# A change to a kernel

A Trainium2 kernel in Tile. Each change is traced through the code before it is run; then its result is given, and at the end why.

## The inputs

From the reference program:

~~~python
kernel_name = 'mk_conv_preact_d2_conv_nhwc96_29db72'
~~~

The reference program's inputs, by name, type and shape:

~~~text
x: float32 [1, 64, 64, 96]
L0_conv_in_proj_w: float32 [96, 384]
L0_conv_conv_w: float32 [192, 1, 3, 3]
L0_conv_conv_b: float32 [192]
L0_conv_x_proj_w: float32 [192, 38]
L0_conv_dt_proj_w: float32 [6, 192]
L0_conv_dt_proj_b: float32 [192]
L0_conv_A_log: float32 [192, 16]
L0_conv_D_skip: float32 [192]
L0_conv_out_proj_w: float32 [192, 96]
L0_conv_ln_g: float32 [192]
L0_conv_ln_b: float32 [192]
L1_conv_W_in: float32 [384, 96]
L1_conv_conv_w: float32 [192, 3]
L1_conv_conv_b: float32 [192]
L1_conv_W_x: float32 [38, 192]
L1_conv_W_dt: float32 [192, 6]
L1_conv_b_dt: float32 [192]
L1_conv_A_log: float32 [192, 16]
L1_conv_D: float32 [192]
L1_conv_W_out: float32 [96, 192]
~~~

## The kernel

This version passes the check below. Parts that the changes do not touch are left out, as marked.

~~~python
from contextlib import ExitStack
import numpy as np
import concourse.bass as bass
import concourse.tile as tile
from concourse import mybir
from concourse._compat import with_exitstack
from concourse.masks import make_identity
F32 = mybir.dt.float32
BF16 = mybir.dt.bfloat16
AF = mybir.ActivationFunctionType
ALU = mybir.AluOpType
PSUM = bass.MemoryType.PSUM
DRAM = bass.MemoryType.DRAM
H = W = 64
L = H * W
C = 96
DI = 192
NS = 16
R = 6
E = R + 2 * NS
P = 128
HALF = DI - P
GRP = 3
NB = 512
NCH = L // NB
CH = 1024
NSC = L // CH
GN_EPS = 1e-5
# ... lines 29 to 36 stand in the diff
NVEC = ALOG + NS + NS // 2
def _log1p_coefficients(degree=9):
    cheb, poly = np.polynomial.chebyshev, np.polynomial.polynomial
    nodes = np.cos((np.arange(degree + 1) + 0.5) * np.pi / (degree + 1))
    at = (nodes + 1) / 2
    in_x = cheb.cheb2poly(cheb.chebfit(nodes, np.log1p(at) / at, degree))
    out = np.zeros(1)
    for a in in_x[::-1]:
        out = poly.polyadd(poly.polymul(out, [-1.0, 2.0]), [a])
    return [float(a) for a in out]
LOG1P = _log1p_coefficients()
WCLASS = ((0, 1, 160), (1, 2, 80), (2, 4, 56), (4, 16, 32))
DIRS = 4
WT = 192
WIN = WCLASS[0][2]
GONE = -105.0
def _log1p_quadratics(degree=8):
    cheb, poly = np.polynomial.chebyshev, np.polynomial.polynomial
    nodes = np.cos((np.arange(degree + 1) + 0.5) * np.pi / (degree + 1))
    at = (nodes + 1) / 2
# ... lines 57 to 64 left out
def free(ap, *dims, at=0):
    return bass.AP(ap.tensor, ap.offset + at, [list(ap.ap[0]), *(list(d) for d in dims)])
def window_classes(t):
    found, at = [], 0
    for lo, hi, steps in WCLASS:
        hi = min(hi, NS // (1 + t))
        found.append((lo, hi - lo, steps, at))
        at += (hi - lo) * DIRS * steps
    return found, at
def reverse(ap):
    part, (step, n) = ap.ap
    return bass.AP(ap.tensor, ap.offset + (n - 1) * step, [list(part), [-step, n]])
def group_norm_scale(nc, sb, ps, grp, stats, name):
    mv = sb.tile([C, 2], F32, name=f"mv_{name}")
    nc.vector.bn_aggr(mv, stats)
    mean, dev, rstd = (sb.tile([C, 1], F32, name=f"{x}_{name}") for x in ("mean", "dev", "rstd"))
    p0 = ps.tile([C, 1], F32, tag="gn", name=f"gn0_{name}")
    nc.tensor.matmul(p0, grp, mv[:, 0:1], start=True, stop=True)
    nc.vector.tensor_scalar(mean, p0, 1.0 / GRP, None, ALU.mult)
    nc.vector.tensor_sub(dev, mv[:, 0:1], mean)
    nc.vector.scalar_tensor_tensor(dev, dev, dev, mv[:, 1:2], ALU.mult, ALU.add)
    p1 = ps.tile([C, 1], F32, tag="gn", name=f"gn1_{name}")
    nc.tensor.matmul(p1, grp, dev, start=True, stop=True)
    nc.vector.tensor_scalar(rstd, p1, 1.0 / GRP, GN_EPS, ALU.mult, ALU.add)
    nc.scalar.activation(rstd, rstd, AF.Sqrt)
    nc.vector.reciprocal(rstd, rstd)
    return mean, rstd
def load_layer(nc, sb, vec, w_z, w_x, dt_w, w_out, name):
    lay = {}
    lay["vec"] = sb.tile([P, NVEC], F32, name=f"vec_{name}")
    nc.sync.dma_start(lay["vec"], vec)
    lay["A"] = sb.tile([P, NVEC - ALOG], F32, name=f"A_{name}")
    nc.scalar.activation(lay["A"], lay["vec"][:, ALOG:], AF.Exp)
    nc.vector.tensor_scalar(lay["A"], lay["A"], -1.0, None, ALU.mult)
    lay["w_z"] = sb.tile([C, 2, P], F32, name=f"wz_{name}")
    nc.scalar.dma_start(lay["w_z"], w_z)
    lay["dt_w"] = sb.tile([R, 2, P], F32, name=f"dtw_{name}")
    nc.scalar.dma_start(lay["dt_w"], dt_w)
    for key, src, n in (("w_x", w_x, E), ("w_out", w_out, C)):
        lay[key] = [
            sb.tile([P, n], F32, name=f"{key}0_{name}"),
            sb.tile([HALF, n], F32, name=f"{key}1_{name}"),
        ]
        nc.sync.dma_start(lay[key][0], src[0:P])
        nc.sync.dma_start(lay[key][1], src[P:DI])
# ... lines 110 to 142 stand in the diff
    nc.tensor.matmul(out, w[1], rhs1, start=False, stop=True)
def conv_in(nc, lay, u, sb, ps, w_in, conv_w, taps, shifted, dbl, name):
    wi = sb.tile([C, 2 * P], F32, name=f"wi_{name}")
    nc.sync.dma_start(wi, w_in)
    cw = sb.tile([C, taps, 2 * P], F32, name=f"cw_{name}")
    nc.scalar.dma_start(
        cw.rearrange("p k d -> p (k d)"),
        conv_w.rearrange("o k d -> o (k d)").to_broadcast([C, taps * 2 * P]),
    )
    for k in range(taps):
        nc.vector.tensor_mul(cw[:, k, :], cw[:, k, :], wi)
    for c in range(NCH):
        col = bass.ts(c, NB)
        for t in range(2):
            pc = ps.tile([P, NB], F32, tag="conv", bufs=3, name=f"pc_{name}_{c}_{t}")
            for k in range(taps):
                nc.tensor.matmul(
                    pc, cw[:, k, t * P : (t + 1) * P], shifted(c, k),
                    start=(k == 0), stop=(k == taps - 1),
                )
            nc.scalar.activation(
                u[:, t, col], pc, AF.Silu, bias=lay["vec"][:, CB + t : CB + t + 1]
            )
        pd = ps.tile([E, NB], F32, tag="dbl", bufs=2, name=f"pd_{name}_{c}")
        over_inner(nc, pd, lay["w_x"], u[:, 0, col], u[0:HALF, 1, col])
        nc.vector.tensor_copy(dbl[:, col], pd)
def make_dt(nc, tc, lay, t, dt, dbl_dram, name):
    bias = lay["vec"][:, DTB + t : DTB + t + 1]
    with tc.tile_pool(name=f"dt_{name}", bufs=2) as sb, tc.tile_pool(
        name=f"dtp_{name}", bufs=2, space=PSUM
    ) as ps:
        for c in range(NCH):
            col = bass.ts(c, NB)
            low = sb.tile([R, NB], F32, tag="low", name=f"low_{name}_{c}")
            nc.sync.dma_start(low, dbl_dram[0:R, col])
# ... lines 178 to 180 left out
            nc.scalar.activation(e, pv, AF.Abs, bias=bias)
            nc.scalar.activation(e, e, AF.Exp, scale=-1.0)
            nc.vector.tensor_scalar(dt[:, col], pv, bias, 0.0, ALU.add, ALU.max)
            p = sb.tile([P, NB], F32, tag="p", name=f"p_{name}_{c}")
            nc.vector.tensor_scalar(p, e, LOG1P[-1], None, ALU.mult)
            for a in LOG1P[-2::-1]:
                nc.vector.scalar_tensor_tensor(p, p, a, e, ALU.add, ALU.mult)
            nc.vector.tensor_add(dt[:, col], dt[:, col], p)
def load_states(nc, out, dbl_dram, first, states, c):
    share = P // len(states)
    for i, n in enumerate(states):
        row = dbl_dram[first + n : first + n + 1, bass.ts(c, CH)]
        nc.sync.dma_start(out[i * share : (i + 1) * share, :], row.to_broadcast([share, CH]))
def scan_tile(nc, lay, t, dt, w, gates, dbl_dram, fold, gate_bias, y, pools, name):
    units = UNITS[t]
    for ui, states in enumerate(units):
        a = lay["A"][:, A_COL[t] + ui : A_COL[t] + ui + 1]
        tag = f"{name}_{ui}"
        b, cc, da = [], [], []
        for c in range(NSC):
            b.append(pools["B"].tile([P, CH], F32, tag="B", name=f"B_{tag}_{c}"))
            load_states(nc, b[c], dbl_dram, R, states, c)
            cc.append(pools["C"].tile([P, CH], F32, tag="C", name=f"C_{tag}_{c}"))
            load_states(nc, cc[c], dbl_dram, R + NS, states, c)
            da.append(pools["dA"].tile([P, CH], F32, tag="dA", name=f"dA_{tag}_{c}"))
            nc.scalar.activation(da[c], dt[:, bass.ts(c, CH)], AF.Exp, scale=a)
        for gi, (backward, cum) in enumerate(gates):
            start = ui == 0 and gi == 0
            stop = ui == len(units) - 1 and gi == len(gates) - 1
            carry = 0.0
            for c in range(NSC)[:: -1 if backward else 1]:
                col = bass.ts(c, CH)
                if gi == 0:
                    nc.vector.tensor_mul(b[c], b[c], w[:, col])
                if cum is None:
                    f, into = b[c], b[c]
                else:
                    into = pools["g"].tile([P, CH], F32, tag="g", name=f"g_{tag}_{gi}_{c}")
                    nc.scalar.activation(into, cum[:, col], AF.Sigmoid, scale=a, bias=gate_bias)
                    nc.vector.tensor_mul(into, into, b[c])
                    f = into
                h = pools["h"].tile([P, CH], F32, tag="h", name=f"h_{tag}_{gi}_{c}")
                if backward:
                    nc.vector.tensor_tensor_scan(
                        reverse(h), reverse(da[c]), reverse(f), carry, ALU.mult, ALU.add
                    )
                    carry = h[:, 0:1]
                else:
                    nc.vector.tensor_tensor_scan(h, da[c], f, carry, ALU.mult, ALU.add)
                    carry = h[:, CH - 1 : CH]
                nc.vector.tensor_mul(into, h, cc[c])
                for k in range(CH // NB):
                    nc.tensor.matmul(
                        y[:, c * CH + k * NB : c * CH + (k + 1) * NB],
                        fold[t], into[:, bass.ts(k, NB)], start=start, stop=stop,
                    )
def layer0_front(nc, tc, out, keep, k, x, xT_dram, name):
# ... lines 238 to 240 left out
    with tc.tile_pool(name=f"front{name}", bufs=1) as sb, tc.tile_pool(
        name=f"frontp{name}", bufs=1, space=PSUM
    ) as ps:
# ... lines 244 to 252 left out
        stats = sb.tile([C, NCH, nc.vector.BN_STATS_DIM], F32, name=f"stats0{name}")
# ... lines 254 to 256 left out
                nc.tensor.transpose(pt[:, bass.ts(j, P)], xt[:, c * (NB // P) + j, :], k["ident"])
# ... lines 258 to 261 left out
        rows = NB // W
# ... lines 263 to 271 left out
def tap_weights(nc, sb, w_in, conv_w, taps, name):
    wi = sb.tile([C, 2 * P], F32, name=f"wi_{name}")
    nc.sync.dma_start(wi, w_in)
    cw = sb.tile([C, taps, 2 * P], F32, name=f"cw_{name}")
    nc.scalar.dma_start(
        cw.rearrange("p k d -> p (k d)"),
        conv_w.rearrange("o k d -> o (k d)").to_broadcast([C, taps * 2 * P]),
    )
    for j in range(taps):
        nc.vector.tensor_mul(cw[:, j, :], cw[:, j, :], wi)
    return cw
def softplus(nc, sb, dt, pv, bias, k, shape, name):
    e, acc, q = (sb.tile([P, *shape], F32, tag=f"sp{n}", name=f"sp{n}_{name}") for n in "eaq")
    nc.scalar.activation(e, pv, AF.Abs, bias=bias)
    nc.scalar.activation(e, e, AF.Exp, scale=-1.0)
    nc.scalar.activation(dt, pv, AF.Relu, bias=bias)
    of = e
    for i, (_, b) in enumerate(LOG1P_Q):
        if i:
            q = sb.tile([P, *shape], F32, tag="spq", name=f"spq_{name}_{i}")
        nc.scalar.activation(q, e, AF.Square, bias=k["quad"][:, i : i + 1])
        nc.vector.scalar_tensor_tensor(acc, q, b, of, ALU.add, ALU.mult)
        of = acc
    nc.vector.scalar_tensor_tensor(dt, acc, LOG1P_S, dt, ALU.mult, ALU.add)
def windows(nc, tc, k, lay, uw, keep, dram, flag):
# ... lines 297 to 300 left out
    with tc.tile_pool(name="win", bufs=1) as sb, tc.tile_pool(
        name="winp", bufs=1, space=PSUM
    ) as ps:
        dblw = sb.tile([E, DIRS, WT], F32, name="dblw")
        for h in range(2):
            pd = ps.tile([E, 2, WT], F32, tag="wp", bufs=2, name=f"pdw_{h}")
# ... lines 307 to 324 left out
        for t in range(2):
            found, n_col = classes[t]
            flat = {}
            for part, key in enumerate("BC"):
                flat[key] = sb.tile([P, n_col], F32, name=f"w{key}_{t}")
                for i in range(1 + t):
                    share = P // (1 + t)
# ... lines 332 to 336 left out
            bias = lay["vec"][:, DTB + t : DTB + t + 1]
# ... lines 338 to 351 left out
            da, g = (sb.tile([P, n_col], F32, tag=f"w{n}", name=f"w{n}_{t}") for n in ("da", "g"))
            ends = sb.tile([P, NS // (1 + t), DIRS], F32, name=f"ends_{t}")
            for func in (AF.Exp, AF.Sigmoid):
                for first, n, steps, at in found:
                    for i in range(n):
# ... lines 357 to 363 left out
                        else:
                            nc.scalar.activation(
                                free(g, *dims, at=at_i), cum[:, :, 0:steps], func,
                                scale=a, bias=k["gate_bias"],
# ... lines 368 to 379 left out
            nc.vector.tensor_mul(g, g, flat["B"])
            h = flat["B"]
            nc.vector.tensor_tensor_scan(h, da, g, 0.0, ALU.mult, ALU.add)
            nc.vector.tensor_mul(g, h, flat["C"])
# ... lines 384 to 397 left out
            if t == 1:
                both = y
# ... lines 400 to 415 left out
        nc.tensor.transpose(pf, worst, k["ident"])
# ... lines 417 to 420 left out
def add_windows(nc, v, ys):
    for t, y in enumerate(ys):
        at = t * L
        for d in range(DIRS):
            if d < 2:
                dims = ((-1, WT),) if d else ((1, WT),)
                src = free(y, (1, WT), at=d * WT)
            else:
                s = -1 if d == 3 else 1
                dims = (s, WT // H), (s * W, H)
                src = free(y, (H, WT // H), (1, H), at=d * WT)
            to = free(v, *dims, at=at + (L - 1 if d % 2 else 0))
            nc.vector.tensor_add(to, to, src)
def layer0_short(nc, tc, k, lay, x, w_in, conv_w, v, xT_dram, dram, keep, flag):
    with tc.tile_pool(name="a", bufs=1) as sb, tc.tile_pool(name="ap", bufs=1, space=PSUM) as ps:
        pad, norm = layer0_front(nc, tc, sb, keep, k, x, xT_dram, "")
        cw = tap_weights(nc, sb, w_in, conv_w, 9, "0")
        uw = sb.tile([P, 2, DIRS, WT], F32, name="uw")
        rows, side = NB // W, WT // H
        for t in range(2):
            bias = lay["vec"][:, CB + t : CB + t + 1]
# ... lines 442 to 455 left out
        for c in (0, NCH - 1, *range(1, NCH - 1)):
            col = bass.ts(c, NB)
            for t in range(2):
                pc = ps.tile([P, NB], F32, tag="conv", bufs=3, name=f"pc_0_{c}_{t}")
# ... lines 460 to 476 left out
def layer0_general(nc, tc, k, lay, x, w_in, conv_w, u, xT_dram, dram, keep):
    dbl_rows = dram.tile([E, L], F32, name="dbl_rows")
    dbl_cols = dram.tile([E, L], F32, name="dbl_cols")
    with tc.tile_pool(name="a", bufs=1) as sb, tc.tile_pool(name="ap", bufs=1, space=PSUM) as ps:
        pad, norm = layer0_front(nc, tc, sb, keep, k, x, xT_dram, "g")
        rows = NB // W
        dbl = sb.tile([E, L], F32, name="dbl0")
# ... lines 484 to 494 left out
    for t in range(2):
        with tc.tile_pool(name=f"seq{t}", bufs=5) as seq:
            def seq_tile(name):
                return seq.tile([P, L], F32, tag="seq", name=f"{name}_{t}")
            def cumulate(dt, name):
# ... lines 500 to 502 left out
                nc.vector.tensor_tensor_scan(
                    reverse(cb), one, reverse(dt), 0.0, ALU.mult, ALU.add
# ... lines 505 to 511 left out
            with ExitStack() as st:
                pools = {
                    k: st.enter_context(tc.tile_pool(name=f"{k}_{t}", bufs=n))
                    for k, n in (("B", 4), ("C", 4), ("dA", 4), ("g", 1), ("h", 2))
                }
                yp = st.enter_context(tc.tile_pool(name=f"y_{t}", bufs=1, space=PSUM))
                y = yp.tile([P, L], F32, tag="y", name=f"yr_{t}")
                scan_tile(nc, lay, t, dt, w, gates, dbl_rows, k["fold"], k["gate_bias"], y, pools, f"r{t}")
                dtc, wc = seq_tile("dtc"), seq_tile("wc")
                for to, of in ((dtc, dt), (wc, w)):
                    nc.scalar.copy(
                        to.rearrange("p (w h) -> p w h", h=H), of.rearrange("p (h w) -> p w h", w=W)
                    )
                for c in range(NCH):
                    col = bass.ts(c, NB)
                    nc.vector.scalar_tensor_tensor(
                        u[:, t, col], u[:, t, col], k["d4"][:, t : t + 1], y[:, col], ALU.mult, ALU.add
# ... lines 529 to 531 left out
                scan_tile(nc, lay, t, dtc, wc, gates, dbl_cols, k["fold"], k["gate_bias"], y, pools, f"c{t}")
                for c in range(NCH):
                    nw = NB // H
                    view = u[:, t, :].rearrange("p (h w) -> p w h", w=W)[:, bass.ts(c, nw), :]
                    nc.vector.tensor_add(
                        view, view, y[:, bass.ts(c, NB)].rearrange("p (w h) -> p w h", h=H)
                    )
    return norm
def layer0_out(nc, tc, k, lay, u, mean0, rstd0, xT_dram, x1, stats):
    with tc.tile_pool(name="e", bufs=2) as sb, tc.tile_pool(name="ep", bufs=2, space=PSUM) as ps:
        gsc = [lay["vec"][:, LNG + t : LNG + t + 1] for t in range(2)]
        bsc = [lay["vec"][:, LNB + t : LNB + t + 1] for t in range(2)]
        mones = k["mones"]
        for c in range(NCH):
            col = bass.ts(c, NB)
            pm = ps.tile([P, NB], F32, tag="pm", name=f"pm_{c}")
            over_inner(nc, pm, mones, u[:, 0, col], u[0:HALF, 1, col])
            sq = sb.tile([P, 2, NB], F32, tag="sq", name=f"sq_{c}")
            for t in range(2):
                nc.vector.tensor_sub(u[:, t, col], u[:, t, col], pm)
                nc.scalar.activation(sq[:, t, :], u[:, t, col], AF.Square)
            pq = ps.tile([P, NB], F32, tag="pq", name=f"pq_{c}")
            over_inner(nc, pq, mones, sq[:, 0, :], sq[0:HALF, 1, :])
            sd = sb.tile([P, NB], F32, tag="sd", name=f"sd_{c}")
            nc.scalar.activation(sd, pq, AF.Sqrt, bias=k["ln_eps"])
            nc.vector.reciprocal(sd, sd)
            for t in range(2):
                nc.vector.scalar_tensor_tensor(
                    u[:, t, col], u[:, t, col], gsc[t], sd, ALU.mult, ALU.mult
                )
        for c in range(NCH):
            col = bass.ts(c, NB)
            xc = sb.tile([C, NB], F32, tag="xc", name=f"xc_{c}")
            nc.sync.dma_start(xc, xT_dram[:, col])
            xn = sb.tile([C, NB], F32, tag="xn", name=f"xn_{c}")
            nc.vector.tensor_scalar(xn, xc, mean0, rstd0, ALU.subtract, ALU.mult)
            for t in range(2):
                pz = ps.tile([P, NB], F32, tag="pz", name=f"pz0_{c}_{t}")
                nc.tensor.matmul(pz, lay["w_z"][:, t, :], xn, start=True, stop=True)
                sz = sb.tile([P, NB], F32, tag="sz", name=f"sz0_{c}_{t}")
                nc.scalar.activation(sz, pz, AF.Silu)
                nc.vector.scalar_tensor_tensor(
                    u[:, t, col], u[:, t, col], bsc[t], sz, ALU.add, ALU.mult
                )
            po = ps.tile([C, NB], F32, tag="po", name=f"po0_{c}")
            over_inner(nc, po, lay["w_out"], u[:, 0, col], u[0:HALF, 1, col])
            nc.vector.tensor_add(x1[:, col], po, xc)
            nc.vector.bn_stats(stats[:, c, :], x1[:, col])
class Ordered:
    def __init__(self, of, tc, last=None):
        self.of, self.tc, self.engine, self.last = of, tc, last is not None, last or {}
    def __getattr__(self, name):
        it = getattr(self.of, name)
        if not self.engine:
            if name not in self.last:
                self.last[name] = Ordered(it, self.tc, {"": None})
            return self.last[name]
        if not callable(it):
            return it
        def call(*args, **kw):
            ins = it(*args, **kw)
            if self.last[""] is not None:
                self.tc.add_manual_dep(
                    ins.ins, self.last[""], mybir.DependencyInfo(
                        mybir.DependencyClass.NoSync, mybir.DependencyReason.DATA
                    ),
                    reason="program order",
                )
            self.last[""] = ins.ins.name
            return ins
# ... lines 602 to 759 stand in the diff
        nc.scalar.copy(parts[32:64, :], rest[32:64, :])
# ... lines 761 to 853 stand in the diff
                    "(k p) d -> p k d", p=P
                ),
                ob,
# ... lines 857 to 899 stand in the diff
                self.decay(s + 2)
            if s < n:
# ... lines 902 to 916 stand in the diff
    with ExitStack() as st:
        Layer1(nc, tc, st, k, lay, w_in, conv_w, x1, stats, c_dram, out, g).run()
@with_exitstack
def tile_kernel(
    ctx: ExitStack, tc: tile.TileContext, x, w_in0, w_z0, cw0, w_x0, dt_w0, w_out0, vec0,
    w_in1, w_z1, cw1, w_x1, dt_w1, w_out1, vec1, out,
):
    nc = tc.nc
    const = ctx.enter_context(tc.tile_pool(name="const", bufs=1))
    dram = ctx.enter_context(tc.tile_pool(name="dram", bufs=1, space=DRAM))
    k = {}
    k["ident"] = ident = const.tile([P, P], F32, name="ident")
    make_identity(nc, ident)
    both = const.tile([P, P], F32, name="both")
    nc.vector.tensor_copy(both, ident)
    nc.vector.tensor_add(both[:, 0:HALF], both[:, 0:HALF], ident[:, HALF:P])
    nc.vector.tensor_copy(both[:, HALF:P], both[:, 0:HALF])
    k["fold"] = (ident, both)
    k["grp"] = grp = const.tile([C, C], F32, name="grp")
    nc.gpsimd.memset(grp, 1.0)
    for sign, base in ((1, 0), (-1, GRP - 1)):
        nc.gpsimd.affine_select(
            out=grp, in_=grp, compare_op=ALU.is_ge, fill=0.0, base=base,
            pattern=[[-GRP * sign, C // GRP], [0, GRP]], channel_multiplier=sign,
        )
    k["ones"] = const.tile([P, P], F32, name="ones")
    nc.gpsimd.memset(k["ones"], 1.0)
    mones = const.tile([P, P], F32, name="mones")
    nc.gpsimd.memset(mones, 1.0 / DI)
    k["mones"] = (mones, mones[0:HALF, :])
    k["gate_bias"] = const.tile([P, 1], F32, name="gate_bias")
    nc.gpsimd.memset(k["gate_bias"], -float(np.log(np.float64(np.float32(1e-12)))))
    k["ln_eps"] = const.tile([P, 1], F32, name="ln_eps")
    nc.gpsimd.memset(k["ln_eps"], LN_EPS)
# ... lines 951 to 968 stand in the diff
    nc.gpsimd.memset(k["within"][:, :, 0:1], 0.0)
    lay0 = load_layer(nc, const, vec0, w_z0, w_x0, dt_w0, w_out0, "0")
    lay1 = load_layer1(nc, const, vec1, w_z1, w_x1, dt_w1, w_out1)
    k["d4"] = const.tile([P, 2], F32, name="d4")
    nc.vector.tensor_scalar(k["d4"], lay0["vec"][:, DSK : DSK + 2], 4.0, None, ALU.mult)
    xT_dram = dram.tile([C, L], F32, name="xT_dram")
    c_dram = dram.tile([NS, L], F32, name="c_dram")
    flag = const.tile([1, 1], mybir.dt.int32, name="flag")
    flag_dram = dram.tile([1, 1], mybir.dt.int32, name="flag_dram")
    def run(general):
        g = "g" if general else ""
        with tc.tile_pool(name=f"one{g}", bufs=1) as one:
            x1 = one.tile([C, L], F32, name=f"x1{g}")
            stats = one.tile([C, NCH, nc.vector.BN_STATS_DIM], F32, name=f"stats1{g}")
            with tc.tile_pool(name=f"res{g}", bufs=1) as res:
                u = res.tile([P, 2, L], F32, name=f"u{g}")
# ... lines 985 to 993 left out
                layer0_out(nc, tc, k, lay0, u, *norm, xT_dram, x1, stats)
            layer1(nc, tc, k, lay1, w_in1, cw1, x1, stats, c_dram, out, g)
# ... lines 996 to 1001 left out
def _vectors(conv_b, dt_b, d, g, b, a_log):
    columns = [_tiles(v).reshape(2, P).T for v in (conv_b, dt_b, d, g, b)]
    low, high = a_log[P:, : NS // 2], a_log[P:, NS // 2 :]
    return np.concatenate([*columns, a_log[:P], np.concatenate([low, high])], axis=1)
def kernel(**inputs):
    import concourse.bacc as _bacc
    from concourse.bass_utils import run_bass_kernel_spmd as _run
# ... lines 1009 to 1013 left out
    arrays = {
        "x": i["x"].reshape(L, C),
        "w_in0": _tiles(l0["in_proj_w"][:, :DI]),
        "w_z0": _tiles(l0["in_proj_w"][:, DI:]).reshape(C, 2, P),
        "cw0": _tiles(l0["conv_w"].reshape(DI, 9).T)[None],
        "w_x0": l0["x_proj_w"],
        "dt_w0": _tiles(l0["dt_proj_w"]).reshape(R, 2, P),
# ... lines 1021 to 1024 left out
        "w_in1": _tiles(w_in1[:, :DI]),
        "w_z1": _tiles(w_in1[:, DI:]).reshape(C, 2, P),
        "cw1": _tiles(l1["conv_w"].T)[None],
        "w_x1": l1["W_x"].T,
        "dt_w1": _tiles(l1["W_dt"].T).reshape(R, 2, P),
# ... lines 1030 to 1034 left out
    args = [
        nc.dram_tensor(f"in_{k}", v.shape, mybir.dt.from_np(v.dtype), kind="ExternalInput").ap()
        for k, v in arrays.items()
    ]
    args.append(nc.dram_tensor("out_0", (L, C), F32, kind="ExternalOutput").ap())
# ... lines 1040 to 1042 left out
    return r.results[0]["out_0"].reshape(i["x"].shape)
~~~

## The check

Each version is built for the chip and then run in the instruction-level simulator with its race detector on. The run must end, and the outputs must be finite and agree with the reference within bounds. A version can fail by a data race, a semaphore race, a deadlock, NaN or inf, wrong values, a read of memory that it has not written, or a refusal by the build. The simulator fills memory that was never written with NaN and refuses most reads of bytes that still belong to an earlier tile. Tile gives a tile its slot at its first write; tiles of one tag take their slots in the order in which the code first writes them, while other ready work may be reordered; a deadlock over slots is found when the kernel is built.

## Change 1, to the kernel above

~~~diff
--- before.py
+++ after.py
@@ -29,8 +29,9 @@
 LN_EPS = 1e-5
 UNITS = ([(n,) for n in range(NS)], [(n, n + NS // 2) for n in range(NS // 2)])
 A_COL = (0, NS)
-UNIT = len(UNITS[0]) + len(UNITS[1])
-CW = CH + NB
+NG, NJ = 3, NS // 2
+UNIT = NJ * NG
+CW = NG * NB
 B_ROWS, DT_ROW, C_ROW = 96, 96, 96 + R
 ROWS = C_ROW + NS
 CB, DTB, DSK, LNG, LNB, ALOG = 0, 2, 4, 6, 8, 10
@@ -110,33 +111,34 @@
     return lay
 def load_layer1(nc, sb, vec, w_z, w_x, dt_w, w_out):
     lay = {}
-    lay["vec"] = sb.tile([P, NVEC], F32, name="vec_1")
-    nc.sync.dma_start(lay["vec"], vec)
-    lay["A"] = sb.tile([P, NVEC - ALOG], F32, name="A_1")
-    nc.scalar.activation(lay["A"], lay["vec"][:, ALOG:], AF.Exp)
+    lay["vec"] = sb.tile([P, NG, 3], F32, name="vec_1")
+    lay["A"] = sb.tile([P, NG, NJ], F32, name="A_1")
+    raw = sb.tile([P, NG, E], F32, name="w_x_raw")
+    lay["w_out"] = sb.tile([P, NG, C], F32, name="w_out_1")
+    for hf in range(2):
+        half = slice(hf * HALF, (hf + 1) * HALF)
+        for to, src in ((raw, w_x), (lay["w_out"], w_out)):
+            nc.sync.dma_start(to[half], src.rearrange("(g p) e -> p g e", g=NG))
+        for g in range(NG):
+            rows = slice(g * HALF, (g + 1) * HALF) if g < 2 else half
+            nc.sync.dma_start(
+                lay["vec"][half, g, :],
+                vec[rows, 0:6].rearrange("p (q t) -> p q t", t=2)[:, :, g // 2],
+            )
+            first = ALOG + (NS if g == 2 else hf * NJ)
+            nc.sync.dma_start(lay["A"][half, g, :], vec[rows, first : first + NJ])
+    nc.scalar.activation(lay["A"], lay["A"], AF.Exp)
     nc.vector.tensor_scalar(lay["A"], lay["A"], -1.0, None, ALU.mult)
     lay["w_z"] = sb.tile([C, 2, P], F32, name="wz_1")
     nc.scalar.dma_start(lay["w_z"], w_z)
     lay["dt_w"] = sb.tile([DT_ROW + R, 2, P], F32, name="dtw_1")
     nc.scalar.dma_start(lay["dt_w"][DT_ROW:], dt_w)
-    lay["w_x"], lay["w_out"] = [], []
-    for t in range(2):
-        raw = sb.tile([P, E], F32, name=f"w_x_raw{t}")
-        w_o = sb.tile([P, C], F32, name=f"w_out{t}_1")
-        for to, src in ((raw, w_x), (w_o, w_out)):
-            if t == 0:
-                nc.sync.dma_start(to, src[0:P])
-            else:
-                nc.sync.dma_start(to[0:HALF], src[P:DI])
-                nc.sync.dma_start(to[HALF:P], src[P:DI])
-        wx = sb.tile([P, ROWS], F32, name=f"w_x{t}_1")
-        nc.gpsimd.memset(wx, 0.0)
-        for copy in range(3):
-            nc.gpsimd.tensor_copy(wx[:, 32 * copy : 32 * copy + NS], raw[:, R : R + NS])
-        nc.gpsimd.tensor_copy(wx[:, DT_ROW : DT_ROW + R], raw[:, 0:R])
-        nc.gpsimd.tensor_copy(wx[:, C_ROW : C_ROW + NS], raw[:, R + NS : E])
-        lay["w_x"].append(wx)
-        lay["w_out"].append(w_o)
+    lay["w_x"] = wx = sb.tile([P, NG, ROWS], F32, name="w_x_1")
+    nc.gpsimd.memset(wx, 0.0)
+    for copy in range(3):
+        nc.gpsimd.tensor_copy(wx[:, :, 32 * copy : 32 * copy + NS], raw[:, :, R : R + NS])
+    nc.gpsimd.tensor_copy(wx[:, :, DT_ROW : DT_ROW + R], raw[:, :, 0:R])
+    nc.gpsimd.tensor_copy(wx[:, :, C_ROW : C_ROW + NS], raw[:, :, R + NS : E])
     return lay
 def over_inner(nc, out, w, rhs0, rhs1):
     nc.tensor.matmul(out, w[0], rhs0, start=True, stop=False)
@@ -602,158 +604,147 @@
         return call
 class Layer1:
     def __init__(self, nc, tc, st, k, lay, w_in, conv_w, x1, stats, c_dram, out, g):
-        self.k, self.lay, self.x1, self.c_dram, self.out = k, lay, x1, c_dram, out
-        self.g = g
+        self.k, self.lay, self.x1, self.c_dram, self.out, self.g = k, lay, x1, c_dram, out, g
         self.pools = {
             n: st.enter_context(tc.tile_pool(name=f"{n}_1{g}", bufs=b))
             for n, b in (
-                ("fix", 1), ("xn", 1), ("uz", 2), ("sp", 1), ("dt", 2), ("dup", 2), ("dbl", 1),
-                ("parts", 2), ("split", 1), ("C", 6), ("dA", 4), ("h", 3), ("v", 1), ("ob", 2),
+                ("fix", 1), ("xn", 1), ("u", 1), ("sz", 2), ("sp", 1), ("dt", 1), ("dup", 2),
+                ("dbl", 1), ("parts", 2), ("split", 1), ("C", 3), ("dA", 3), ("h", 3), ("p", 3),
+                ("v", 1), ("ob", 2),
             )
         }
         fix = self.pools["fix"]
-        cw = tap_weights(nc, fix, w_in, conv_w, 3, f"1{g}")
-        self.cw = cw
+        self.cw = tap_weights(nc, fix, w_in, conv_w, 3, f"1{g}")
         with tc.tile_pool(name=f"gn1{g}", bufs=1, space=PSUM) as ps:
-            mean, self.rstd = group_norm_scale(nc, fix, ps, k["grp"], stats, f"1{g}")
+            self.mean, self.rstd = group_norm_scale(nc, fix, ps, k["grp"], stats, f"1{g}")
         self.shift = fix.tile([C, 1], F32, name=f"shift1{g}")
         nc.vector.scalar_tensor_tensor(
-            self.shift, mean, -1.0, self.rstd, ALU.mult, ALU.mult
+            self.shift, self.mean, -1.0, self.rstd, ALU.mult, ALU.mult
         )
-        self.diag = fix.tile([P, 2, P], F32, name=f"diag{g}")
-        for t in range(2):
+        self.diag = fix.tile([P, NG, P], F32, name=f"diag{g}")
+        for i in range(NG):
             nc.vector.tensor_scalar(
-                self.diag[:, t, :], k["ident"], lay["vec"][:, DSK + t : DSK + t + 1], None, ALU.mult
+                self.diag[:, i, :], k["ident"], lay["vec"][:, i, 2:3], None, ALU.mult
             )
         self.last = fix.tile([P, UNIT], F32, name=f"last{g}")
-        for n, b, width in (("f", 2, CH), ("y0", 1, CH), ("y1", 1, NB), ("misc", 1, NB)):
+        for n, width in (("B", CH), ("f", CH), ("misc", NB), *((f"y{i}", NB) for i in range(NG))):
             self.pools[n] = st.enter_context(
-                tc.tile_pool(name=f"{n}_1{g}", bufs=b, space=PSUM)
+                tc.tile_pool(name=f"{n}_1{g}", bufs=1, space=PSUM)
             )
         self.nc = Ordered(nc, tc)
-        self.warm = True
-    def tile(self, pool, shape, name, dtype=F32):
-        return self.pools[pool].tile(shape, dtype, tag=name, name=f"{name}{self.g}_{self.at}")
-    def misc(self, shape, name):
-        if self.warm:
-            shape = [shape[0], CH // NB, *shape[1:]]
-            at = self.pools["f"].tile(shape, F32, tag="f", name=f"{name}{self.g}_{self.at}")
-            return at[:, 0]
-        return self.pools["misc"].tile(shape, F32, tag="misc", name=f"{name}{self.g}_{self.at}")
-    def half1(self, hf):
+        self.warm = 0
+    def tile(self, pool, shape, name, at, dtype=F32):
+        return self.pools[pool].tile(shape, dtype, tag=name, name=f"{name}{self.g}_{at}")
+    def misc(self, shape, name, at):
+        pool, full = "misc", shape
+        if self.warm is not None:
+            pool = ("misc", "f", "B")[self.warm % 3]
+            self.warm += 1
+            if pool != "misc":
+                full = [shape[0], CH // NB, *shape[1:]]
+        tile = self.pools[pool].tile(full, F32, tag=pool, name=f"{name}{self.g}_{at}")
+        return tile if pool == "misc" else tile[:, 0]
+    def half(self, hf):
         return slice(hf * HALF, (hf + 1) * HALF)
-    def both_tiles(self, c, name, taps, evict):
-        nc = self.nc
-        for hf in range(2):
-            self.at = c
-            ps = self.misc([P, NB], f"{name}0{hf}")
-            for j, (w, xn) in enumerate(taps):
-                nc.tensor.matmul(
-                    ps, w[:, 0:P], xn[:, hf * NB : hf * NB + NB],
-                    start=(j == 0), stop=(j == len(taps) - 1),
-                )
-            evict(0, slice(hf * NB, hf * NB + NB), ps)
+    def tokens(self, hf):
+        return slice(hf * NB, (hf + 1) * NB)
+    def by_group(self, c, name, taps, evict):
+        for g in range(NG):
+            ps = self.misc([P, NB], f"{name}{g}", c)
+            for j, (w, x) in enumerate(taps):
+                for hf in range(2):
+                    self.nc.tensor.matmul(
+                        ps[self.half(hf), :], w[:, g * HALF : (g + 1) * HALF],
+                        x[:, self.tokens(hf)], start=(j == 0), stop=(j == len(taps) - 1),
+                    )
+            evict(g, slice(g * NB, (g + 1) * NB), ps)
             yield
-        self.at = c
-        ps = self.misc([P, NB], f"{name}1")
-        for j, (w, xn) in enumerate(taps):
-            for hf in range(2):
-                nc.tensor.matmul(
-                    ps[self.half1(hf), :], w[:, P : P + HALF], xn[:, hf * NB : hf * NB + NB],
-                    start=(j == 0), stop=(j == len(taps) - 1),
-                )
-        evict(1, slice(CH, CW), ps)
-        yield
     def front_u(self, c, of):
         nc, lay = self.nc, self.lay
-        self.at = c
-        of["xn"] = xn = self.tile("xn", [C, CH + 2], "xn")
+        of["xn"] = xn = self.tile("xn", [C, CH + 2], "xn", c)
         back = 2 if c else 0
         if not c:
             nc.gpsimd.memset(xn[:, 0:2], 0.0)
-        nc.scalar.activation(
-            xn[:, 2 - back :], self.x1[:, c * CH - back : (c + 1) * CH], AF.Identity,
-            scale=self.rstd, bias=self.shift,
-        )
-        of["u"] = u = self.tile("uz", [P, CW], "u")
+            for hf in range(2):
+                nc.vector.tensor_scalar(
+                    xn[:, 2 + hf * NB : 2 + (hf + 1) * NB], self.x1[:, self.tokens(hf)],
+                    self.mean, self.rstd, ALU.subtract, ALU.mult,
+                )
+        else:
+            nc.scalar.activation(
+                xn[:, 2 - back :], self.x1[:, c * CH - back : (c + 1) * CH], AF.Identity,
+                scale=self.rstd, bias=self.shift,
+            )
+        of["u"] = u = self.tile("u", [P, CW], "u", c)
         yield
-        def with_bias(t, col, ps):
-            nc.scalar.activation(
-                u[:, col], ps, AF.Identity, bias=lay["vec"][:, CB + t : CB + t + 1]
-            )
-        yield from self.both_tiles(
-            c, "pc", [(self.cw[:, j, :], xn[:, j : j + CH]) for j in range(3)], with_bias
+        yield from self.by_group(
+            c, "pc", [(self.cw[:, j, :], xn[:, j : j + CH]) for j in range(3)],
+            lambda g, col, ps: nc.scalar.activation(
+                u[:, col], ps, AF.Identity, bias=lay["vec"][:, g, 0:1]
+            ),
         )
     def front_z(self, c, of):
-        self.at = c
-        of["sz"] = sz = self.tile("uz", [P, CW], "sz")
+        of["sz"] = sz = self.tile("sz", [P, CW], "sz", c)
         w_z = self.lay["w_z"].rearrange("c t p -> c (t p)")
-        yield from self.both_tiles(
+        yield from self.by_group(
             c, "pz", [(w_z, of["xn"][:, 2 : 2 + CH])],
-            lambda t, col, ps: self.nc.scalar.copy(sz[:, col], ps),
+            lambda g, col, ps: self.nc.scalar.copy(sz[:, col], ps),
         )
     def silu(self, *tiles):
         for a in tiles:
             self.nc.scalar.activation(a, a, AF.Silu)
     def front_dbl(self, c, of):
         nc, lay, u = self.nc, self.lay, of["u"]
-        self.at = c
-        of["dbl"] = dbl = self.tile("dbl", [ROWS, CH], "dbl")
+        of["dbl"] = dbl = self.tile("dbl", [ROWS, CH], "dbl", c)
         for hf in range(2):
-            self.at = c
-            ps = self.misc([ROWS, NB], f"pd{hf}")
-            half = self.half1(hf)
-            nc.tensor.matmul(
-                ps, lay["w_x"][0], u[:, hf * NB : hf * NB + NB], start=True, stop=False
-            )
-            nc.tensor.matmul(ps, lay["w_x"][1][half, :], u[half, CH:CW], start=False, stop=True)
-            nc.scalar.copy(dbl[:, hf * NB : hf * NB + NB], ps)
+            ps = self.misc([ROWS, NB], f"pd{hf}", c)
+            for g in range(NG):
+                nc.tensor.matmul(
+                    ps, lay["w_x"][self.half(hf), g, :], u[self.half(hf), g * NB : (g + 1) * NB],
+                    start=(g == 0), stop=(g == NG - 1),
+                )
+            nc.scalar.copy(dbl[:, self.tokens(hf)], ps)
             if hf:
                 nc.sync.dma_start(self.c_dram[:, bass.ts(c, CH)], dbl[C_ROW : C_ROW + NS, :])
             yield
     def front_v(self, c, of):
         nc, lay, dbl = self.nc, self.lay, of["dbl"]
-        self.at = c
-        of["e"], of["dt"] = e, dt = self.tile("sp", [P, CW], "e"), self.tile("dt", [P, CW], "dt")
-        def v_parts(t, col, ps):
-            bias = lay["vec"][:, DTB + t : DTB + t + 1]
-            nc.scalar.activation(e[:, col], ps, AF.Abs, bias=bias)
-            nc.scalar.activation(dt[:, col], ps, AF.Relu, bias=bias)
+        of["e"], of["dt"] = self.tile("sp", [P, CW], "e", c), self.tile("dt", [P, CW], "dt", c)
+        def v_parts(g, col, ps):
+            bias = lay["vec"][:, g, 1:2]
+            nc.scalar.activation(of["e"][:, col], ps, AF.Abs, bias=bias)
+            nc.scalar.activation(of["dt"][:, col], ps, AF.Relu, bias=bias)
         rows = slice(DT_ROW, DT_ROW + R)
-        yield from self.both_tiles(
+        yield from self.by_group(
             c, "pv", [(lay["dt_w"][rows].rearrange("r t p -> r (t p)"), dbl[rows, :])], v_parts
         )
     def front_dt(self, c, of):
         nc, e, dt = self.nc, of["e"], of["dt"]
         nc.scalar.activation(e, e, AF.Exp, scale=-1.0)
-        self.at = c
-        acc, last = self.tile("sp", [P, CW], "acc"), e
+        acc, last = self.tile("sp", [P, CW], "acc", c), e
         for i, (_, b) in enumerate(LOG1P_Q):
-            self.at = f"{c}_{i}"
-            q = self.tile("sp", [P, CW], "q")
+            q = self.tile("sp", [P, CW], "q", f"{c}_{i}")
             nc.scalar.activation(q, e, AF.Square, bias=self.k["quad"][:, i : i + 1])
             nc.vector.scalar_tensor_tensor(acc, q, b, last, ALU.add, ALU.mult)
             last = acc
             yield
         nc.vector.scalar_tensor_tensor(dt, acc, LOG1P_S, dt, ALU.mult, ALU.add)
-        self.at = c
-        w = self.tile("dt", [P, CW], "w")
+        w = self.tile("dt", [P, CW], "w", c)
         (nc.gpsimd if c else nc.vector).tensor_mul(w, dt, of["u"])
-        dt1, w1 = self.tile("dup", [P, CH], "dt1"), self.tile("dup", [P, CH], "w1")
-        for to, src in ((dt1, dt), (w1, w)):
+        for key, src in (("dts", dt), ("ws", w)):
+            of[key] = both = self.tile("dup", [P, NG, CH], key, c)
             for share in range(2):
                 for hf in range(2):
                     nc.sync.dma_start(
-                        to[self.half1(share), hf * NB : hf * NB + NB], src[self.half1(hf), CH:CW]
-                    )
-        of["dts"], of["w"] = (dt[:, 0:CH], dt1), (w[:, 0:CH], w1)
+                        both[self.half(share), :, self.tokens(hf)],
+                        src[self.half(hf), :].rearrange("p (g s) -> p g s", g=NG),
+                    )
         yield
     def front_b(self, c, of):
         nc, dbl = self.nc, of["dbl"]
-        self.at = c
-        of["B"] = parts = self.tile("parts", [B_ROWS, CH], "parts", BF16)
-        rest = self.tile("split", [B_ROWS, CH], "rest")
-        mid = self.tile("split", [B_ROWS, CH], "mid", BF16)
+        of["B"] = parts = self.tile("parts", [B_ROWS, CH], "parts", c, BF16)
+        rest = self.pools["sp"].tile([B_ROWS, CH], F32, tag="q", name=f"rest{self.g}_{c}")
+        mid = self.tile("split", [B_ROWS, CH], "mid", c, BF16)
         nc.scalar.copy(parts, dbl[0:B_ROWS, :])
         nc.gpsimd.tensor_sub(rest, dbl[0:B_ROWS, :], parts)
         yield
@@ -761,93 +752,75 @@
         nc.scalar.copy(mid[64:96, :], rest[64:96, :])
         nc.gpsimd.tensor_sub(parts[64:96, :], rest[64:96, :], mid[64:96, :])
         yield
-    def load(self, s):
-        self.at, of = s, self.units[s]
-        of["C"] = self.tile("C", [P, CH], "C")
-        c, i = divmod(s, UNIT)
-        load_states(self.nc, of["C"], self.c_dram, 0, (UNITS[0] + UNITS[1])[i], c)
+    def load(self, pair):
+        c, j = divmod(pair, NJ)
+        self.C[pair] = self.tile("C", [P, CH], "C", pair)
+        load_states(self.nc, self.C[pair], self.c_dram, 0, (j, j + NJ), c)
+    def spread(self, pair):
+        c, j = divmod(pair, NJ)
+        self.B[pair] = b = self.tile("B", [P, CH], "B", pair)
+        for hf in range(2):
+            self.nc.tensor.matmul(
+                b[:, self.tokens(hf)], self.k["pick"][:, j, :],
+                self.chunks[c]["B"][:, self.tokens(hf)], start=True, stop=True,
+            )
     def decay(self, s):
-        self.at = s
-        c, i = divmod(s, UNIT)
-        self.units[s]["dA"] = da = self.tile("dA", [P, CH], "dA")
+        (c, i), g = divmod(s, UNIT), s % NG
+        self.units[s]["dA"] = da = self.tile("dA", [P, CH], "dA", s)
         self.nc.scalar.activation(
-            da, self.chunks[c]["dts"][i // NS], AF.Exp, scale=self.lay["A"][:, i : i + 1]
+            da, self.chunks[c]["dts"][:, g, :], AF.Exp,
+            scale=self.lay["A"][:, g, i // NG : i // NG + 1],
         )
-    def spread(self, s):
-        self.at = s
-        c, i = divmod(s, UNIT)
-        self.units[s]["f"] = f = self.tile("f", [P, CH], "f")
-        for hf in range(2):
-            col = bass.ts(hf, NB)
-            self.nc.tensor.matmul(
-                f[:, col], self.k["pick"][:, i, :], self.chunks[c]["B"][:, col],
-                start=True, stop=True,
-            )
     def scan(self, s):
-        self.at, of = s, self.units[s]
-        c, i = divmod(s, UNIT)
-        self.nc.vector.tensor_mul(of["f"], of["f"], self.chunks[c]["w"][i // NS])
-        of["h"] = self.tile("h", [P, CH], "h")
+        of, (c, i), g = self.units[s], divmod(s, UNIT), s % NG
+        f = self.tile("f", [P, CH], "f", s)
+        self.nc.vector.tensor_mul(f, self.B[s // NG], self.chunks[c]["ws"][:, g, :])
+        of["h"] = self.tile("h", [P, CH], "h", s)
         self.nc.vector.tensor_tensor_scan(
-            of["h"], of["dA"], of["f"], self.last[:, i : i + 1] if c else 0.0, ALU.mult, ALU.add
+            of["h"], of["dA"], f, self.last[:, i : i + 1] if c else 0.0, ALU.mult, ALU.add
         )
     def keep_last(self, s):
         i = s % UNIT
         self.nc.scalar.copy(self.last[:, i : i + 1], self.units[s]["h"][:, CH - 1 : CH])
     def times_c(self, s):
         of = self.units[s]
-        self.nc.gpsimd.tensor_mul(of["C"], of["C"], of["h"])
+        of["p"] = self.tile("p", [P, CH], "p", s)
+        self.nc.gpsimd.tensor_mul(of["p"], self.C[s // NG], of["h"])
     def fold(self, s):
-        nc, k, terms = self.nc, self.k, self.units[s]["C"]
-        c, i = divmod(s, UNIT)
-        of, self.at = self.chunks[c], c
-        if i == 0:
-            of["y0"] = self.tile("y0", [P, CH], "y0")
-        if i == NS:
-            of["y1"] = self.tile("y1", [P, NB], "y1")
+        nc, k, of, (c, i), g = self.nc, self.k, self.units[s], divmod(s, UNIT), s % NG
+        chunk = self.chunks[c]
+        if i < NG:
+            chunk[f"y{g}"] = self.tile(f"y{g}", [P, NB], f"y{g}", c)
             nc.tensor.matmul(
-                of["y1"], self.diag[:, 1, :], of["u"][:, CH:CW], start=True, stop=False
+                chunk[f"y{g}"], self.diag[:, g, :], chunk["u"][:, g * NB : (g + 1) * NB],
+                start=True, stop=False,
             )
         for hf in range(2):
-            col = bass.ts(hf, NB)
-            if i == 0:
-                nc.tensor.matmul(
-                    of["y0"][:, col], self.diag[:, 0, :], of["u"][:, col], start=True, stop=False
-                )
-            if i < NS:
-                nc.tensor.matmul(
-                    of["y0"][:, col], k["fold"][0], terms[:, col],
-                    start=False, stop=(i == NS - 1),
-                )
-            else:
-                nc.tensor.matmul(
-                    of["y1"][self.half1(hf), :], k["fold"][1][:, 0:HALF], terms[:, col],
-                    start=False, stop=(i == UNIT - 1),
-                )
-    def gate(self, c, t):
-        of, col = self.chunks[c], (slice(0, CH), slice(CH, CW))[t]
-        self.at = c
-        if t == 0:
-            of["v"] = self.tile("v", [P, CW], "v")
-        self.nc.vector.tensor_mul(of["v"][:, col], of[f"y{t}"], of["sz"][:, col])
+            nc.tensor.matmul(
+                chunk[f"y{g}"][self.half(hf), :], k["fold"][1][:, 0:HALF],
+                of["p"][:, self.tokens(hf)], start=False, stop=(i >= UNIT - NG),
+            )
+    def gate(self, c, g):
+        of, col = self.chunks[c], slice(g * NB, (g + 1) * NB)
+        if g == 0:
+            of["v"] = self.tile("v", [P, CW], "v", c)
+        self.nc.vector.tensor_mul(of["v"][:, col], of[f"y{g}"], of["sz"][:, col])
     def back(self, c):
-        nc, k, lay, of = self.nc, self.k, self.lay, self.chunks[c]
-        self.gate(c, 1)
-        v = of["v"]
-        yield
+        nc, k, lay, v = self.nc, self.k, self.lay, self.chunks[c]["v"]
         for hf in range(2):
-            self.at = c
-            po = self.misc([P, NB // P, C], f"po{hf}")
-            half = self.half1(hf)
+            po = self.misc([P, NB // P, C], f"po{hf}", c)
+            half = self.half(hf)
             for j in range(NB // P):
-                at = hf * NB + j * P
-                for i, (lhsT, rhs) in enumerate((
-                    (v[:, at : at + P], lay["w_out"][0]),
-                    (v[half, CH + j * P : CH + (j + 1) * P], lay["w_out"][1][half, :]),
-                    (self.x1[:, c * CH + at : c * CH + at + P], k["ident"][0:C, 0:C]),
-                )):
-                    nc.tensor.matmul(po[:, j, :], lhsT, rhs, start=(i == 0), stop=(i == 2))
-            ob = self.tile("ob", [P, NB // P, C], "ob")
+                at = c * CH + hf * NB + j * P
+                terms = [
+                    (v[half, g * NB + j * P : g * NB + (j + 1) * P], lay["w_out"][half, g, :])
+                    for g in range(NG)
+                ] + [(self.x1[:, at : at + P], k["ident"][0:C, 0:C])]
+                for i, (lhsT, rhs) in enumerate(terms):
+                    nc.tensor.matmul(po[:, j, :], lhsT, rhs, start=(i == 0), stop=(i == NG))
+                if j == 1:
+                    yield
+            ob = self.tile("ob", [P, NB // P, C], "ob", f"{c}_{hf}")
             nc.scalar.copy(ob, po)
             nc.sync.dma_start(
                 self.out[c * CH + hf * NB : c * CH + (hf + 1) * NB].rearrange(
@@ -857,43 +830,48 @@
             )
             yield
     def between(self, c):
-        yield from () if c + 1 == NSC else self.front_u(c + 1, self.chunks[c + 1])
+        more = c + 1 < NSC
+        if more:
+            after, this = self.chunks[c + 1], self.chunks[c]
+            yield from self.front_u(c + 1, after)
+        else:
+            for _ in range(NG + 1):
+                yield
         if c:
             yield from self.back(c - 1)
-        if c + 1 < NSC:
-            after, this = self.chunks[c + 1], self.chunks[c]
+        if more:
             yield from self.front_z(c + 1, after)
             self.silu(after["u"], after["sz"], *(() if c else (this["sz"],)))
             yield from self.front_dbl(c + 1, after)
-            yield from self.front_v(c + 1, after)
+            b = self.front_b(c + 1, after)
+            for _ in self.front_v(c + 1, after):
+                next(b, None)
+                yield
             yield from self.front_dt(c + 1, after)
-            yield from self.front_b(c + 1, after)
     def run(self):
         n = NSC * UNIT
         self.chunks = [{} for _ in range(NSC)]
         self.units = [{} for _ in range(n)]
+        self.C, self.B = {}, {}
         of = self.chunks[0]
-        for step in (self.front_u(0, of),):
-            for _ in step:
-                pass
+        for _ in self.front_u(0, of):
+            pass
         self.silu(of["u"])
-        for step in (self.front_dbl, self.front_b, self.front_v, self.front_dt, self.front_z):
+        for step in (self.front_dbl, self.front_v, self.front_b, self.front_dt, self.front_z):
             for _ in step(0, of):
                 pass
-        self.warm = False
-        for s in range(3):
-            self.load(s)
-        for s in range(2):
-            self.decay(s)
+        self.warm = None
+        self.load(0)
+        self.load(1)
+        self.decay(0)
+        self.decay(1)
         self.spread(0)
-        for s in range(n + 2):
-            c, i = divmod(s, UNIT)
+        for s in range(n + NG):
+            (c, i), g = divmod(s, UNIT), s % NG
             if i == 0 and c < NSC:
                 work = self.between(c)
-            if s + 3 < n:
-                self.load(s + 3)
-            if s + 1 < n:
-                self.spread(s + 1)
+            if g == 0 and s // NG + 2 < n // NG:
+                self.load(s // NG + 2)
             if 0 < s <= n - UNIT:
                 self.keep_last(s - 1)
             if s + 2 < n:
@@ -902,15 +880,17 @@
                 self.scan(s)
             if 1 <= s <= n:
                 self.times_c(s - 1)
-            if s >= 2:
+            if 2 <= s <= n + 1:
                 self.fold(s - 2)
-            if i == NS + 2:
-                self.gate(c, 0)
-            if c < NSC and i >= (0 if c + 1 < NSC else 3):
+            if g == NG - 1 and s + 1 < n:
+                self.spread(s // NG + 1)
+            if s >= UNIT and i < NG:
+                self.gate(c - 1, g)
+            if c < NSC:
                 next(work, None)
-            if i == UNIT - 1:
-                for _ in work:
-                    pass
+                if i == UNIT - 1:
+                    for _ in work:
+                        pass
         for _ in self.back(NSC - 1):
             pass
 def layer1(nc, tc, k, lay, w_in, conv_w, x1, stats, c_dram, out, g):
@@ -951,18 +931,12 @@
     k["quad"] = const.tile([P, len(LOG1P_Q)], F32, name="quad")
     for i, (a, _) in enumerate(LOG1P_Q):
         nc.gpsimd.memset(k["quad"][:, i : i + 1], a)
-    k["pick"] = pick = const.tile([B_ROWS, NS + NS // 2, P], BF16, name="pick")
+    k["pick"] = pick = const.tile([B_ROWS, NJ, P], BF16, name="pick")
     for r in range(0, B_ROWS, 32):
-        rows = slice(r, r + 32)
-        for first, n, at, cols in (
-            (0, NS, 0, slice(0, P)),
-            (0, NS // 2, NS, slice(0, HALF)),
-            (NS // 2, NS // 2, NS, slice(HALF, P)),
-        ):
-            width = cols.stop - cols.start
+        for hf in range(2):
             nc.gpsimd.tensor_copy(
-                pick[rows, at : at + n, cols],
-                free(ident[rows, :], (1, n), (0, width), at=r + first),
+                pick[r : r + 32, :, hf * HALF : (hf + 1) * HALF],
+                free(ident[r : r + 32, :], (1, NJ), (0, HALF), at=r + hf * NJ),
             )
     k["within"] = const.tile([P, DIRS, WIN], F32, name="within")
     nc.gpsimd.memset(k["within"], 1.0)
~~~

### Trace

1. The diff in order.
   - Constants: `NG, NJ = 3, 8`, `UNIT = 24`, `CW = NG * NB = 1536`, the same two values as before.
   - `load_layer1`: grouped `vec_1`, `A_1`, `w_x_raw` and `w_out_1`, filled by DMAs, and `w_x_1`, filled from `w_x_raw` on GpSimd.
   - `Layer1.__init__`: SBUF pools change. `uz` (2) becomes `u` (1) and `sz` (2), `dt` falls to 1, `C` and `dA` to 3, and `p` (3) is new. PSUM becomes B, f, misc, y0, y1, y2, all with one buffer.
   - `misc` rotates over three pools during warm-up; `by_group` replaces `both_tiles`.
   - The `front_*` methods, `spread`, `scan`, `times_c`, `fold`, `gate` and `back` go by group.
   - `between` and `run` are rescheduled.
   - `pick` shrinks to `[96, 8, 128]`.

2. Do the new weights hold the right channels? For g < 2, `rows` is g*64 to g*64+64 of column t = 0. For g = 2, `rows = half` of t = 1, whose two halves the old code already used as copies of channels 128 to 191. For `A`, g < 2 takes ALOG + hf*8, so states hf*8 + j; g = 2 takes ALOG + 16, where `_vectors` put low states in rows 0-63 and high states in 64-127. `load_states` with `(j, j + NJ)` and `pick` with `at=r + hf * NJ` give the same state per half. These agree.

3. PSUM banks: B 4 KiB = 2, f 2, misc 1, y0 to y2 3, in all 8 of 8. The `gn1` pool closes first. In warm-up, `[P, 2, 512]` in f and B is 4 KiB and `[:, 0]` is one bank. Full but legal.

4. SBUF bytes per partition, rounding each tile up to 32.
   - const: 512+512+384+512+512, three small tiles 96, pick 2048, within 2560, layer 0 160+96+2048+320+768, layer 1 64+96+480+1152+2048+1440, d4 and flag 64: 15872.
   - `one`: 16384+192 = 16576.
   - fix: 1024+3072+160+1536+96 = 5888.
   - Others: xn 4128, u 6144, sz 12288, sp 18432, dt 12288, dup 49152, dbl 4096, parts 4096, split 2048, C/dA/h/p 49152, v 6144, ob 3072: 171040.
   - The total is 209376. The Trainium skill (SBUF) gives about 208 KiB usable, 212992 bytes. The printed tiles fit with about 3,500 to spare.

5. Does `first_mm` of one half spoil the other in `by_group`? The hf = 0 output covers partitions 0-63 and hf = 1 covers 64-127, both with `start=(j == 0)`. The Trainium skill (PSUM) says the clear reaches the bank times the quadrants written, so quadrants 0-1 and 2-3 stay apart. In `fold`, the diag matmul starts all 128 partitions and the two halves accumulate after it; stop falls at i = 21, 22, 23. No fault.

6. Is `front_b` finished before `front_dt` uses tag `q`? The three yields of `front_v` give three `next(b, None)`, and `front_b` has two yields with nothing after the second. All readers of `rest` are then emitted, so `q` can follow it.

7. B has one buffer: can `spread(1)` get its slot? Pair 0 is read by `scan(0)`, `scan(1)`, `scan(2)`; `spread` is called at s = 2, after `scan(2)`. The readers precede it in code. The f tile of `scan(s)` follows the scan of s-1 on the same engine. Both proceed.

8. The pool `u` has one buffer. Who still reads `u` of chunk c when `u` of chunk c+1 is first written? Readers of chunk 0's `u`: `silu`, the dbl matmuls, the w product, and `fold`: `self.diag[:, g, :], chunk["u"][:, g * NB : (g + 1) * NB]` under `if i < NG`. `fold(s - 2)` places those at s = 2, 3, 4.

9. The steps of `run` with c = 0:
   - s = 0: `work = between(0)`; the last `next(work)` runs `front_u(1)` to its first yield. It writes xn and calls tile() for `u`; no slot is taken.
   - s = 1: `next(work)` emits pc0 into misc (six matmuls), then the activation into `u[:, 0:512]` of chunk 1, the first write.
   - s = 2: `fold(0)` emits diag 0; then `next(work)` emits pc1 into misc and its eviction.
   - s = 3: `fold(1)` emits diag 1; then pc2.
   - s = 4: `fold(2)` emits diag 2, the last reader of chunk 0's `u`.

10. Can the s = 1 activation wait harmlessly for diag 2? Its slot is free only after every accessor of the old `u`, so after diag 2. Until it runs, pc0 keeps misc, because `warm` is now None, `misc` always picks pool `misc`, and that has one buffer. pc1 at s = 2 therefore waits for that activation. On TensorE, pc1 stands before diag 1 and diag 2.

11. Could the scheduler move diag 2 ahead of pc1? Both go through `self.nc = Ordered(nc, tc)`, whose `add_manual_dep(ins.ins, self.last[""], ...)` ties each instruction to the previous one on that engine. So diag 2 follows pc1. The cycle is: pc1 waits for misc, held until the activation into `u(1)`; that waits for the slot of `u(0)`, held until diag 2; diag 2 is ordered behind pc1. Nothing breaks it, and no timing is involved. The old pool `uz` with two buffers gave `u(1)` a slot of its own.

12. Remaining single buffers: `dt` and `w` of chunk c are last read inside `front_dt(c)`, so they free early. `v(c)` is first written at the start of chunk c+1, after `back(c-1)` was driven out in chunk c. `xn(c+1)` follows `front_z(c)`. No further cycle appears there.

13. Weighing: the data mapping, PSUM banks and printed SBUF total hold up. The cycle over the `u` slot, misc and TensorE program order is met on every schedule, in the first chunk. Since slots are assigned at build, the forecast is a deadlock reported there before any simulation.

Verdict before the run: it deadlocks (chance of passing: 4 in 100).

### Result

The version deadlocked.

~~~text
DeadlockException: Deadlock detected!
Tile u_1_1304 (needed by I-1321, InstActivation from kernel.py::594) is waiting for a slot of tag 'u' of pool 'u_1' (bufs=1); all of that tag's slots are held by u_0_1177.
Tile pc1_1_1338 (needed by I-1339, InstMatmult from kernel.py::594) is waiting for a slot of tag 'misc' of pool 'misc_1' (bufs=1); all of that tag's slots are held by pc0_1_1314.
Tile C_4_1406 (needed by I-1407, InstDMACopy from kernel.py::594) is waiting for a slot of tag 'C' of pool 'C_1' (bufs=3); all of that tag's slots are held by C_1_1283, C_2_1293, C_3_1346.
If the tiles on a line above must be live at the same time, raise bufs= for their tag or give some of them another tag.
  line 1014, in kernel: with tile.TileContext(nc) as tc:
~~~

## Trying a fix

Steps 9 to 11 found this cycle: u_1_1304 waits for u_0_1177, whose last reader is the diag 2 matmul; pc1_1_1338 waits for pc0_1_1314 and precedes diag 2 in TensorE order. C_4_1406 is stalled behind it. Diag 2 must be issued before pc1.

~~~diff
--- before.py
+++ after.py
@@ -790,10 +790,4 @@
         nc, k, of, (c, i), g = self.nc, self.k, self.units[s], divmod(s, UNIT), s % NG
         chunk = self.chunks[c]
-        if i < NG:
-            chunk[f"y{g}"] = self.tile(f"y{g}", [P, NB], f"y{g}", c)
-            nc.tensor.matmul(
-                chunk[f"y{g}"], self.diag[:, g, :], chunk["u"][:, g * NB : (g + 1) * NB],
-                start=True, stop=False,
-            )
         for hf in range(2):
             nc.tensor.matmul(
@@ -801,4 +795,11 @@
                 of["p"][:, self.tokens(hf)], start=False, stop=(i >= UNIT - NG),
             )
+    def begin_y(self, c, g):
+        chunk = self.chunks[c]
+        chunk[f"y{g}"] = self.tile(f"y{g}", [P, NB], f"y{g}", c)
+        self.nc.tensor.matmul(
+            chunk[f"y{g}"], self.diag[:, g, :], chunk["u"][:, g * NB : (g + 1) * NB],
+            start=True, stop=False,
+        )
     def gate(self, c, g):
         of, col = self.chunks[c], slice(g * NB, (g + 1) * NB)
@@ -887,4 +888,6 @@
             if s >= UNIT and i < NG:
                 self.gate(c - 1, g)
+            if c < NSC and i < NG:
+                self.begin_y(c, g)
             if c < NSC:
                 next(work, None)
~~~

Diag 2 now comes at i = 2, after the gate that frees y2 and before pc1, so the waiting activation into u can finish. The folds of a group start two steps after its diag, which keeps the accumulation order. No space is added, and the yield counts stay. The risk is a race or wrong values that the build never reached; the mapping recounts well. Chance of passing: 80 in 100.

The patched version passed the check.

The run confirms that the build and the simulation complete with `("u", 1)` kept; the patched version was not run on a chip. The patch cures the fault and adds no ordering edge of its own. It gives up little: the y tiles are taken two steps earlier. "Diag 2 must be issued before pc1" is too strong: a second buffer for `u`, given the space, also breaks the cycle. The C line's link stays inferred from code.

## Why change 1 failed

The deciding rule is that a slot is reused only after all accessors of its old tile, here with one more: `Ordered` ties each instruction to the one before it on its engine. The first is Tile's slot rule, the second is in the kernel's code; the message shows the waiting, and the edges come from the code. Before the change `("uz", 2)` gave the next chunk's `u` a slot that did not wait for the current chunk's diag matmuls.

On a chip. The build stops while the instructions are being ordered, so no program exists and nothing reaches a chip.

The trace in hindsight. Steps 8 to 11 decided it, and they hold. The SBUF sum of 209376 bytes recounts, and the patched version, which leaves every pool as it was, comes to the same. The trace did not follow tag `C`: the second tile of that tag is read up to `times_c(5)`, whose `h` needs `decay(5)`, and `Ordered` puts that behind the blocked activation on ScalarE, so its line is likely a follow-on. The first result settles that the build ends in the deadlock and raises no complaint about space before it; steps 2, 5 and 6 concern code whose data mapping and flags the patched version keeps, and it met the check.

To carry over. When a software-pipelined kernel cuts the buffers of a tag, find the last reader of the tile whose slot is reused and the first write of the tile that takes it, in emission order. If the write comes first, follow what waits for it, over slots (here a one-buffer PSUM tile) and forced engine order. It is a deadlock if that chain reaches a reader of the old tile.
